# A change to a kernel

A Trainium2 kernel in raw Bass. Each change is traced through the code before it is run; then its result is given, and at the end why.

## The inputs

From the reference program:

~~~python
kernel_name = 'mk_adj_ffn_d4_adj_r2_01db31'
~~~

The reference program's inputs, by name, type and shape:

~~~text
x: float32 [2048, 128]
adj: int32 [2048, 2048]
L0_gnn_W: float32 [128, 128]
L0_gnn_a: float32 [256, 1]
L0_ffn_Wg: float32 [128, 8]
L0_ffn_bg: float32 [8]
L0_ffn_W1: float32 [8, 128, 256]
L0_ffn_b1: float32 [8, 256]
L0_ffn_W2: float32 [8, 256, 128]
L0_ffn_b2: float32 [8, 128]
L1_gnn_W: float32 [128, 128]
L1_gnn_a: float32 [256]
L1_ffn_W_in: float32 [128, 644]
L1_ffn_conv_w: float32 [384, 4]
L1_ffn_conv_b: float32 [384]
L1_ffn_dt_bias: float32 [4]
L1_ffn_A_log: float32 [4]
L1_ffn_D: float32 [4]
L1_ffn_norm_w: float32 [256]
L1_ffn_W_out: float32 [256, 128]
L1_ffn_W_lin: float32 [128, 128]
L1_ffn_b_lin: float32 [128]
L2_gnn_weight: float32 [256, 128]
L2_gnn_bias: float32 [128]
L2_ffn_Wg: float32 [8, 128]
L2_ffn_bg: float32 [8]
L2_ffn_W1: float32 [8, 512, 128]
L2_ffn_b1: float32 [8, 512]
L2_ffn_W2: float32 [8, 128, 512]
L2_ffn_b2: float32 [8, 128]
L3_gnn_W: float32 [128, 128]
L3_gnn_a: float32 [256, 1]
L3_gnn_wtrans: float32 [256, 128]
L3_ffn_W_fx: float32 [512, 128]
L3_ffn_b_fx: float32 [512]
L3_ffn_W_x: float32 [512, 128]
L3_ffn_b_x: float32 [512]
L3_ffn_W_slice: float32 [64, 64]
L3_ffn_b_slice: float32 [64]
L3_ffn_temperature: float32 [1, 8, 1, 1]
L3_ffn_hy_in_w: float32 [1168, 512]
L3_ffn_hy_conv_w: float32 [640, 3]
L3_ffn_hy_conv_b: float32 [640]
L3_ffn_hy_dt_bias: float32 [8]
L3_ffn_hy_A_log: float32 [8]
L3_ffn_hy_D: float32 [8]
L3_ffn_hy_fcD_w: float32 [8, 512]
L3_ffn_hy_norm_w: float32 [512]
L3_ffn_hy_out_w: float32 [512, 512]
L3_ffn_out_w: float32 [128, 512]
L3_ffn_out_b: float32 [128]
~~~

## The kernel

This version passes the check below. Parts that the changes do not touch are left out, as marked.

~~~python
from contextlib import ExitStack
import numpy as np
import concourse.bass as bass
from concourse import mybir
F32 = mybir.dt.float32
BF16 = mybir.dt.bfloat16
F32R = mybir.dt.float32r
I32 = mybir.dt.int32
ALU = mybir.AluOpType
ACT = mybir.ActivationFunctionType
AX = mybir.AxisListType
P = 128
N = 2048
D = 128
NT = N // P
NG = N // 512
EPS = 1e-5
SLOPE = 0.2
RISE = 1.0 - SLOPE
CLAMP = 75.0 / RISE
E = 8
HC = {"L0": 2, "L2": 4}
# ... lines 23 to 28 left out
DI = 256
NH = 4
HD = DI // NH
NS = 64
SH = 8
SG = 64
SI = 512
HYP = 2 * SI + 2 * NS + 2 * SH
STAGES = ["gnn0", "moe0", "gnn1", "mamba", "sage", "moe2", "gnn3", "slice"]
def program(nc, t, outs):
    with ExitStack() as ctx:
# ... lines 40 to 48 left out
        def later(name, count):
            return reused[name][1] + count
        def S(name):
            name = reused.get(name, (name,))[0]
            if name not in sems:
                sems[name] = ctx.enter_context(nc.semaphore(name))
            return sems[name]
        x = sb("x", [P, NT, D])
        hT = sb("hT", [P, N])
        adjT = sb("adjT", [P, NT, N], BF16)
        ps = ctx.enter_context(nc.psum_tensor("ps", [P, 8, 512], F32))
        ident = sb("ident", [P, P])
# ... lines 61 to 78 left out
        KF = sb("KF", [P, 2, NT])
# ... lines 80 to 112 left out
        comb_dram = {L: nc.dram_tensor(f"comb_{L}", [E, N], F32, kind="Internal").ap() for L in ("L0", "L2")}
# ... lines 114 to 122 left out
        y_rows = part(NT * D).rearrange("p (i d) -> p i d", d=D)
# ... lines 124 to 128 left out
        y_gated = part(2 * DI).rearrange("p (b n) -> p b n", b=2)
# ... lines 130 to 132 left out
        conv_c = [expert_in[0:NS, 1536:2048], rows[0:NS, 2 * DI:4 * DI]]
# ... lines 134 to 143 left out
        after = sb("after", [P, P])
        ones = sb("ones", [P, P])
# ... lines 146 to 167 left out
        def in_adj(n, rows=P):
            a_o[0] += n
            assert a_o[0] <= NT * N // 2
            return adj_words[0:rows, a_o[0] - n:a_o[0]]
        wx_h = expert_in[0:NS, 0:SH * D].rearrange("p (h d) -> p h d", h=SH)
        o6 = SH * D
        ws_T, bx_T = expert_in[0:NS, o6:o6 + SG], expert_in[0:NS, o6 + SG:o6 + SG + SH]
        o6 += SG + SH
        bs_b, temp_b = expert_in[:, o6:o6 + SG], expert_in[:, o6 + SG:o6 + SG + SH]
        wfx_T = in_adj(SI)
        bfx_T = in_adj(4)
        hy_in = in_adj(4 * HYP).rearrange("p (k n) -> p k n", k=4)
        hy_cw = in_adj(6 * 3).rearrange("p (q k) -> p q k", q=6)
        hy_cb = in_adj(6)
        hy_small = in_adj(4 * SH).rearrange("p (q h) -> p q h", q=4)
        hy_fcD = in_adj(4 * SH).rearrange("p (k h) -> p k h", k=4)
        hy_nw = in_adj(4)
        hy_out = in_adj(4 * SI).rearrange("p (k n) -> p k n", k=4)
        wo_T = in_adj(4 * D).rearrange("p (k d) -> p k d", k=4)
        ob_b = in_adj(D)
        logit_w = expert_in[:, 1168:1168 + SI]
        logit_c = top[:, :, :, :].rearrange("p r i e -> p (r i e)")[:, 0:SI]
        A_T = in_adj(SI)
        q_rows = in_adj(SI)
        sn_rec = in_adj(SI)
        st_T = in_adj(4 * SG).rearrange("p (k g) -> p k g", k=4)
        block_o = in_adj(4 * P).rearrange("p (k g) -> p k g", k=4)
        slice_w = in_adj(4 * D).rearrange("p (k d) -> p k d", k=4)
        hc_raw = in_adj(6 * 66).rearrange("p (q l) -> p q l", q=6)
        hc = in_adj(6 * SG).rearrange("p (q l) -> p q l", q=6)
        hc_tanh = in_adj(6 * SG).rearrange("p (q l) -> p q l", q=6)
        yg_T = in_adj(4 * SG).rearrange("p (k g) -> p k g", k=4)
        hx_rows = in_adj(SI, SG)
        hy_a = in_adj(SI, SG)
# ... lines 202 to 208 stand in the diff
        s_exp = big[:, o5 + 1024:o5 + 2560].rearrange("p (b n) -> p b n", b=3)
        s_sw = big[:, o5 + 2560:o5 + 4096].rearrange("p (b n) -> p b n", b=3)
        s_acc = big[:, o5 + 4096:o5 + 4608]
        h_all = big[:, 4 * N:5 * N].rearrange("p (i d) -> p i d", d=D)
        hz, hy_b, hy_mix = (Gf[0:SG, N + q * SI:N + (q + 1) * SI] for q in range(3))
# ... lines 214 to 217 left out
        before = sb("before", [SG, SG])
        low = sb("low", [SG, SG])
        ones_bf = sb("ones_bf", [P, P], BF16)
        c_rest = sb("c_rest", [P, SI])
        c_parts = sb("c_parts", [P, SI], BF16)
        block = ctx.enter_context(nc.Block())
        def norm_row(n, i):
            if n == 4:
                return y_rows[:, i, :]
# ... lines 227 to 241 left out
        def norm_pool(pool, n, c):
            tiles = slice(4 * c, 4 * c + 4)
            pool.wait_ge(S("mean_var"), NT * n + 4 * (c + 1))
            pool.tensor_scalar(std[:, tiles], mean_var[:, tiles, 1], EPS, None, ALU.add).then_inc(S("std"), 1)
            pool.wait_ge(S("std"), NG * n + c + 1)
            pool.tensor_tensor(rstd[:, tiles], std[:, tiles], power[:, :], ALU.pow).then_inc(S("rstd"), 1)
        def norm_std(act, n, c):
            tiles = slice(4 * c, 4 * c + 4)
            act.wait_ge(S("mean_var"), NT * n + 4 * (c + 1))
            act.activation(std[:, tiles], mean_var[:, tiles, 1], ACT.Sqrt, bias=EPS).then_inc(S("std"), 1)
# ... lines 252 to 254 left out
        def norm_vector(dve, n, c):
            tiles = slice(4 * c, 4 * c + 4)
            if not rooted_by_pool(n, c):
                dve.wait_ge(S("std"), NG * n + c + 1)
                dve.reciprocal(rstd[:, tiles], std[:, tiles]).then_inc(S("rstd"), 1)
# ... lines 260 to 266 left out
        def norm_scalar(act, n, c):
            act.wait_ge(S("shift"), NG * n + c + 1)
            norm_ring_free(act, n, c)
            for i in range(4 * c + 2, 4 * c + 4):
                act.activation(norm_row(n, i), x[:, i, :], ACT.Identity, bias=shift[:, i:i + 1],
                               scale=rstd[:, i:i + 1]).then_inc(S("h_rows_act"), 1)
        def warm(pe, bank, count):
            pe.wait_ge(S("zeros"), 1)
            for _ in range(count):
                pe.matmul(ps[:, bank, 0:256], zeros[:, 0:P], zeros[:, 0:256], start=True, stop=True)
        def norm_tensor(pe, n, c, bank):
            for i in range(4 * c, 4 * c + 4):
# ... lines 279 to 282 left out
                pe.transpose(ps[:, bank, (i % 4) * P:(i % 4 + 1) * P], norm_row(n, i), ident[:, :])\
                    .then_inc(S("h_turned"), 1)
        def norm_turned(act, n, c, bank):
            act.wait_ge(S("h_turned"), NT * n + 4 * (c + 1))
            act.copy(hT[:, c * 512:(c + 1) * 512], ps[:, bank, :]).then_inc(S("hT"), 1)
# ... lines 288 to 297 left out
        def pair(b0, c0, c1):
            return ps[:, b0:b0 + 2, 0:2 * VC].rearrange("p b (k c) -> p b k c", c=VC)[:, :, :, c0:c1]
# ... lines 300 to 313 left out
        def gat_tensor(pe, L, n):
# ... lines 315 to 337 left out
            for c in range(NG):
                if c >= 2:
                    pe.wait_ge(S("hT"), NG * n + c - 1)
                if c == NG - 1 and L != "L0":
                    warm(pe, 1, 16)
# ... lines 343 to 348 left out
            warm(pe, 0, 8)
            pe.wait_ge(S("scores"), NG * (l + 1))
            pe.transpose(ps[0:NT, 0, 0:P], scores[:, 1, :], ident[:, :]).then_inc(S("scores_turned"), 1)
# ... lines 352 to 413 left out
        def gat_scalar(act, L, n):
# ... lines 415 to 439 left out
            for s in range(PASSES[L]):
                sign = -1.0 if s else 1.0
                act.wait_ge(S("rise_at"), SEG0[L] // NG + s + 1)
                act.activation(Rcol[:, s, :], rise_at[:, s, :], ACT.Exp, bias=0.0 if s else -SHIFT,
                               scale=sign * RISE).then_inc(S("Rcol"), 1)
# ... lines 445 to 447 left out
                act.activation(F[:, s, :], s2_rel[:, s, :], ACT.Exp, scale=sign * SLOPE).then_inc(S("F"), 1)
            act.wait_ge(S("KF"), SEG0[L] // NG + PASSES[L])
            for k, c, sign in gat_segments(L):
                act.wait_ge(S("R"), k + 1)
                for j in range(NT):
                    at = NT * k + j
                    if at >= AHEAD:
                        act.wait_ge(S("weights"), at - AHEAD + 1)
                    act.activation(scaled[:, j % AHEAD, :], ps[:, 6 + k % 2, :], ACT.Identity, bias=0.0,
                                   scale=KF[:, sign, j:j + 1]).then_inc(S("scaled"), 1)
# ... lines 458 to 480 left out
        def add_rows(dve, L, c):
            tiles = slice(4 * c, 4 * c + 4)
            at = {"L0": 0, "L1": NG, "L3": 2 * NG}[L] + c + 1
            dve.wait_ge(S("att"), at)
# ... lines 485 to 490 left out
        def add_negative(dve, L, c):
# ... lines 492 to 494 left out
            at = {"L0": 0, "L3": NG}[L] + c + 1
            dve.wait_ge(S("elu"), at)
            dve.wait_ge(S("elu_sum"), at)
            dve.scalar_tensor_tensor(x[:, tiles, :], elu[:, c % 2, :, :], 1.0, x[:, tiles, :],
                                     ALU.min, ALU.add).then_inc(S("x_updates"), 1)
        def gat_vector(dve, L, n):
# ... lines 501 to 529 left out
            def weigh(k, c, sign, j):
                at = NT * k + j
                if L == "L0" and j == 0:
                    dve.wait_ge(S(f"adj_landed{c}"), 32)
                dve.wait_ge(S("scaled"), at + 1)
                if at >= SLOTS:
                    dve.wait_ge(S("weights_used"), at - SLOTS + 1)
# ... lines 537 to 539 left out
            def attend(k, c, sign):
# ... lines 541 to 549 left out
                dve.tensor_tensor(by_pair(out[:, c % 2, :, :]), pair(b0, 0, D),
                                  rowrec[:, k % 2, :].rearrange("p (b k) -> p b k", k=2).unsqueeze(3)
                                  .to_broadcast([P, 2, 2, D]), ALU.mult).then_inc(S(name), 1)
# ... lines 553 to 621 left out
        def hT_high(act, n, c):
            hT_ready(act, n, c)
            cols = slice(c * 512, (c + 1) * 512)
            act.copy(hT_parts[:, 0, cols], hT[:, cols]).then_inc(S("hT_hi"), 1)
# ... lines 626 to 683 left out
        def moe_scalar(act, L, n):
# ... lines 685 to 689 left out
            for i, e, c, k in items:
                at = base + i
                act.wait_ge(S("up"), at + 1)
                act.wait_ge(S("h_lo"), at // 2 + 1)
                act.activation(act_h[:, i % RING, :], ps[:, up_bank(i), :], ACT.Gelu if L == "L0" else ACT.Relu,
                               bias=b1_T[L][:, e * HC[L] + k:e * HC[L] + k + 1]).then_inc(S("act_h"), 1)
                if i % 2:
                    act.wait_ge(S("act_h"), at + 1 + RING)
                    act.wait_ge(S("down"), at + 1)
# ... lines 699 to 701 left out
        def moe_vector(dve, L, n):
            m, pairs, base = MOE[L], E * ITEMS[L] // 2, BASE[L]
            count = [RANK_STEPS * m]
            def step(ins):
# ... lines 706 to 747 left out
            def mix(e, c):
                at = e * NG + c
# ... lines 750 to 753 left out
                bias = b2_T[:, m, e:e + 1]
# ... lines 755 to 762 left out
                dve.wait_ge(S("prod"), MIXES[L] + at + 1)
# ... lines 764 to 822 left out
        def moe_sync(sp, L, n):
# ... lines 824 to 832 left out
            def mix(e, s):
                sp.dma_start(comb_b[:, s, :],
                             comb_dram[L][bass.ds(e, 1), :].to_broadcast([P, N])).then_inc(S(f"comb_b{s}"), 16)
# ... lines 836 to 842 left out
            sp.wait_ge(S("comb_out"), later("comb_out", 16 * (m + 1)))
# ... lines 844 to 852 left out
        PARTS = [(0, 0, P), (1, P, P), (2, 2 * P, P)]
        NQ = len(PARTS)
        HALO = 3
# ... lines 856 to 866 left out
        def mamba_tensor(pe, n):
# ... lines 868 to 872 left out
            pe.wait_ge(S("m_halved"), later("m_halved", 3))
# ... lines 874 to 879 left out
            def conv_in(g, q):
# ... lines 881 to 884 left out
                _, c0, w = PARTS[q]
# ... lines 886 to 921 left out
            pe.matmul(ps[:, 4, 64:128], ones[:, :], dts[:, 4, :], start=True, stop=True).then_inc(S("m_cum"), 1)
# ... lines 923 to 973 left out
        def mamba_scalar(act, n):
            act.wait_ge(S("mamba_loaded"), 16 * 10)
            act.activation(exp_A[:, :], small_in[:, 1, :], ACT.Exp).then_inc(S("m_expA"), 1)
            for i in range(NT):
# ... lines 978 to 980 left out
                act.activation(z_tanh[:, i % 2, :], ps[:, i % 4, 0:DI], ACT.Tanh).then_inc(S("m_z_tanh"), 1)
            act.wait_ge(S("m_dt_abs"), 1)
            act.activation(dts[:, 2, :], dts[:, 1, :], ACT.Exp, scale=-1.0).then_inc(S("m_dt_exp"), 1)
            act.wait_ge(S("m_dt_exp"), 1)
            act.activation(dts[:, 5, :], dts[:, 2, :], ACT.Ln, bias=1.0).then_inc(S("m_dt_ln"), 1)
            def seed(g, q):
                _, c0, w = PARTS[q]
                if g is not FIRST:
                    act.wait_ge(S("m_conv_tap"), g * 9 + 3 * (q + 1))
                    act.copy(conv_raw[:, q, 0:HALO], conv_raw[:, q, 512:512 + HALO]).then_inc(S("m_halo"), 1)
# ... lines 991 to 994 left out
                act.copy(conv_raw[0:w, q, HALO:HALO + 512], ps[0:w, bank, :]).then_inc(S("m_conv_raw"), 1)
                act.activation(conv[0:w, q, :], ps[0:w, bank, :], ACT.Identity, bias=conv_b[0:w, q:q + 1],
                               scale=conv_w[0:w, q, HALO:HALO + 1]).then_inc(S("m_conv_seed"), 1)
            def tanh(g, q):
                w = PARTS[q][2]
                act.wait_ge(S("m_conv_tap"), g * 9 + (9 + 3 * (q + 1)))
                act.activation(conv_tanh[0:w, q, :], conv[0:w, q, :], ACT.Tanh).then_inc(S("m_conv_tanh"), 1)
# ... lines 1002 to 1006 left out
            def rows(g):
                for i in range(4):
# ... lines 1009 to 1012 left out
                    act.copy(xb_rows[:, i, :], ps[:, 4 + i % 2, 0:DI + NS]).then_inc(S("m_rows"), 1)
# ... lines 1014 to 1022 left out
            def body(g, last):
                def copy_turned(i):
                    on_chunk(act, g, "m_yT_turned", i)
                    on_chunk(act, g, "m_out", i - 2)
                    act.copy(y_T[:, i % 2, :], ps[:, 3, 0:DI]).then_inc(S("m_yT"), 1)
                def tail(i):
# ... lines 1029 to 1032 left out
                    act.copy(y_rows[:, bass.ds(g * 4 + i, 1), :], ps[:, 3, DI:DI + D]).then_inc(S("m_y_rows"), 1)
# ... lines 1034 to 1096 left out
        def mamba_vector(dve, n):
# ... lines 1098 to 1101 left out
            dve.wait_ge(S("m_proj"), later("m_proj", 1))
            dve.memset(ones[:, :], 1.0).then_inc(S("m_clear"), 1)
# ... lines 1104 to 1125 left out
            dve.wait_ge(S("m_expA"), later("m_expA", 1))
# ... lines 1127 to 1136 left out
            def silu(g, q):
                at = min(q, NQ - 1)
                rows = slice(0, P) if q < 2 else slice((q - 2) * NS, (q - 1) * NS)
                dve.wait_ge(S("m_conv_tanh"), g * NQ + (NQ + at + 1))
# ... lines 1141 to 1171 left out
            def body(g, last):
                def heads(ap, rows, c, w):
                    return ap[0:rows, bass.ds(g * 16 + c * NH, NH)].unsqueeze(2).to_broadcast([rows, NH, w])
                for i in range(4):
# ... lines 1176 to 1180 left out
                    dve.tensor_tensor(state[:, 1 - b, :].rearrange("p (h d) -> p h d", h=NH),
                                      state[:, b, :].rearrange("p (h d) -> p h d", h=NH),
                                      heads(carry[:, 1, :], NS, i, HD), ALU.mult).then_inc(S("m_state_aged"), 1)
# ... lines 1184 to 1220 left out
            def add_outputs(g):
# ... lines 1222 to 1225 left out
                for i in range(4 * g, 4 * g + 4):
                    dve.scalar_tensor_tensor(x[:, i, :], y_rows[:, i, :], sumsq[:, i:i + 1], x[:, i, :],
# ... lines 1228 to 1232 left out
        def add_to_rows(pool, n, bias, name, loaded, count):
            hT_ready(pool, n)
            pool.wait_ge(S(loaded), 16 * count)
            pool.tensor_tensor(x[:, :, :], x[:, :, :], bias[:, :].unsqueeze(1).to_broadcast([P, NT, D]), ALU.add)\
                .then_inc(S(name), 1)
        PW = 3 * D + 1
        def sage_tensor(pe, n):
# ... lines 1240 to 1245 left out
            for c in range(NG):
                if c >= 2:
                    pe.wait_ge(S("hT"), NG * n + c - 1)
                if c == NG - 1:
                    warm(pe, 6 + c % 2, 36)
# ... lines 1251 to 1256 left out
            warm(pe, 0, 32)
# ... lines 1258 to 1277 left out
            warm(pe, 4 + (NG - 1) % 2, 12)
# ... lines 1279 to 1284 left out
        def sage_scalar(act, n):
            def second(c):
                a = slice(4 * c, 4 * c + 4)
                act.wait_ge(S("g_r"), c + 1)
                act.copy(sage_y[:, a, D:2 * D], sage_r[:, a, :]).then_inc(S("g_y2"), 1)
            for c in range(NG):
                norm_turned(act, n, c, 6 + c % 2)
            for c in range(NG):
                act.wait_ge(S("g_in"), 4 * c + 4)
                act.copy(four(sage_y[:, 4 * c:4 * c + 4, 0:D]), group_of(c)[:, :, :, 0:D]).then_inc(S("g_y1"), 1)
# ... lines 1295 to 1302 left out
        def sage_vector(dve, n):
# ... lines 1304 to 1308 left out
            def third(c):
                a = slice(4 * c, 4 * c + 4)
# ... lines 1311 to 1313 left out
            for c in range(NG):
                a = slice(4 * c, 4 * c + 4)
# ... lines 1316 to 1327 left out
            for i in range(NT):
                b, c, q = i % 2, i // 4, i % 4
                dve.wait_ge(S("g_sums"), i + 1)
                dve.reciprocal(sage_rec[:, b:b + 1], ps[:, b, 3 * D:PW]).then_inc(S("g_rec"), 1)
# ... lines 1332 to 1352 left out
        last = {name: NT + 2 for name in CHUNKS} | {
            "m_conv_in": NQ * NG, "m_diag": 2, "m_conv_raw": NQ * NG, "m_conv_seed": NQ * NG, "m_conv_tap": 9 * NG,
            "m_conv_tanh": NQ * NG, "m_conv": 4 * NG, "m_cb": NG, "m_cb_masked": NG, "m_halo": NQ * (NG - 1),
            "m_zd": NT, "m_z_tanh": NT, "m_z_gate": NT, "m_dt_raw": NT, "m_dt_bias": 2, "m_dt_abs": 1,
# ... lines 1357 to 1363 stand in the diff
            return reused[name][1] + count
        LOGITS = [0, 1, 6, 7]
        S_LOADED = 16 * 15
        HPARTS = [(0, P), (1, P), (2, P), (3, P), (4, NS), (5, NS)]
        def heads8(ap, rows, w):
            return ap.unsqueeze(2).to_broadcast([rows, SH, w])
        def by_head(ap):
            return ap.rearrange("p (h g) -> p h g", h=SH)
        def slice_weights_tensor(pe):
            pe.wait_ge(S("logits_loaded"), later("logits_loaded", 16 * 5))
            for h in range(SH):
                pe.matmul(ps[:, 4, h * SG:(h + 1) * SG], wx_h[:, h, :], ws_T, start=True, stop=True)
            for h in range(SH):
                mm = pe.matmul(ps[:, 5, h * SG:(h + 1) * SG], bx_T[:, h:h + 1].to_broadcast([NS, P]), ws_T,
                               start=True, stop=True)
            mm.then_inc(S("s_weights"), 1)
        def slice_tensor(pe, n):
# ... lines 1381 to 1393 left out
            for w in range(0, SI, 256):
# ... lines 1395 to 1397 left out
            warm(pe, 2, 26)
            for i in range(NT):
# ... lines 1400 to 1404 left out
                pe.matmul(ps[:, 4, :], h_all[:, i, :], s_sw[:, i % 3, :], start=False, stop=False,
                          skip_group_check=True).then_inc(S("s_A"), 1)
                on_tile(pe, "s_swT", i - 2)
                for k in range(4):
                    mm = pe.transpose(ps[:, 2 + i % 2, k * P:(k + 1) * P], s_sw[:, i % 3, k * P:(k + 1) * P],
# ... lines 1410 to 1425 stand in the diff
                               start=(k == 0), stop=(k == 3))
            mm.then_inc(S("y_dt_in"), 1)
            for q, w in HPARTS:
                c0 = SI + q * P if q < 4 else 2 * SI + (q - 4) * NS
# ... lines 1430 to 1436 stand in the diff
            pe.wait_ge(S("y_tdA"), after_mamba("y_tdA", 2))
            pe.wait_ge(S("s_loaded"), later("s_loaded", S_LOADED))
            pe.matmul(ps[0:SG, 4, :], after[0:SG, 0:SG], hy_tdA[:, 0, :], start=True, stop=True)\
# ... lines 1440 to 1442 left out
            pe.matmul(ps[0:SG, 2, 0:SG], hc[0:NS, 4, :], hc[0:NS, 5, :], start=True, stop=True)
            for k in range(4):
                mm = pe.matmul(ps[0:SG, 2, SG:SG + SH], hc[:, k, :], hy_fcD[:, k, :], start=(k == 0), stop=(k == 3))
            mm.then_inc(S("y_cb"), 1)
            for k in range(4):
                mm = pe.transpose(ps[0:SG, 6, k * P:(k + 1) * P], hc[:, k, :], ident[:, :])
            mm.then_inc(S("y_turned"), 1)
            warm(pe, 7, 22)
            pe.wait_ge(S("y_mix"), after_mamba("y_mix", 2))
            pe.wait_ge(S("y_rows"), after_mamba("y_rows", 1))
            for h in range(SH):
# ... lines 1454 to 1465 stand in the diff
                    mm = pe.matmul(ps[:, 3, c * SG:(c + 1) * SG], hy_out[:, k, c * P:(c + 1) * P], yg_T[:, k, :],
                                   start=(k == 0), stop=(k == 3))
            mm.then_inc(S("y_o"), 1)
            warm(pe, 2, 7)
            pe.wait_ge(S("y_block"), after_mamba("y_block", 3))
            for c in range(4):
                mm = pe.matmul(ps[:, 2, c * P:(c + 1) * P], block_o[:, c, :], wo_T[:, c, :], start=True, stop=True)
            mm.then_inc(S("y_q"), 1)
            pe.wait_ge(S("y_slice_w"), after_mamba("y_slice_w", 1))
            for c in range(NG):
                for i in range(4):
                    at = (4 * c + i) * P
                    for k in range(4):
                        mm = pe.matmul(ps[:, 4 + c, i * P:(i + 1) * P], sw_T[:, k, at:at + P], slice_w[:, k, :],
                                       start=(k == 0), stop=(k == 3))
                mm.then_inc(S("s_mixed"), 1)
        def slice_scalar(act, n):
# ... lines 1483 to 1488 left out
            for i in range(NT):
# ... lines 1490 to 1494 left out
                if i == 4:
                    act.wait_ge(S("x_updates"), need["slice"])
                act.copy(sw_T[:, :, i * P:(i + 1) * P],
                         ps[:, 2 + i % 2, :].rearrange("p (k n) -> p k n", k=4)).then_inc(S("s_swT"), 1)
                if i == 5:
# ... lines 1500 to 1505 stand in the diff
            act.activation(hy_small[0:SG, 1, :], hy_small[0:SG, 1, :], ACT.Exp).then_inc(S("y_exp"), 1)
            act.wait_ge(S("y_exp"), after_mamba("y_exp", 2))
            act.activation(hy_dt[:, 3, :], hy_dt[:, 2, :], ACT.Ln, bias=1.0).then_inc(S("y_ln"), 1)
# ... lines 1509 to 1518 stand in the diff
            for s in range(2):
                act.wait_ge(S("y_spans"), after_mamba("y_spans", s + 1))
                act.activation(hy_dec[:, s, :], ps[0:SG, 4 + s, :], ACT.Exp).then_inc(S("y_dec"), 1)
            act.wait_ge(S("y_turned"), after_mamba("y_turned", 1))
# ... lines 1523 to 1537 stand in the diff
                on_tile(pool, "s_rec", i)
                on_tile(pool, "s_turned", i - 3)
                if i >= 3:
                    pool.wait_ge(S("s_acc"), max(1, i - 3))
                pool.tensor_tensor(by_head(s_sw[:, i % 3, :]), by_head(s_exp[:, i % 3, :]),
                                   heads8(s_rec[:, i % 2, :], P, SG), ALU.mult).then_inc(S("s_sw"), 1)
                if i:
                    on_tile(pool, "s_sw", i)
                    if i > 1:
                        pool.wait_ge(S("s_acc"), i - 1)
                    pool.tensor_tensor(s_acc, s_sw[:, 0, :] if i == 1 else s_acc, s_sw[:, i % 3, :], ALU.add)\
                        .then_inc(S("s_acc"), 1)
            pool.wait_ge(S("s_loaded"), later("s_loaded", S_LOADED))
            pool.tensor_tensor(x[:, :, :], x[:, :, :], ob_b.unsqueeze(1).to_broadcast([P, NT, D]), ALU.add)\
                .then_inc(S("s_x_bias"), 1)
        def slice_weights_vector(dve, step):
            if step == 0:
                dve.wait_ge(S("logits_loaded"), later("logits_loaded", 16 * 5))
# ... lines 1556 to 1562 stand in the diff
                dve.wait_ge(S("s_weights"), later("s_weights", 1))
                dve.wait_ge(S("s_temp"), later("s_temp", 2))
                dve.tensor_tensor(by_head(logit_w), by_head(ps[:, 4, :]), heads8(temp_b, P, SG), ALU.mult)\
                    .then_inc(S("s_logit_w"), 1)
                dve.tensor_tensor(by_head(logit_c), by_head(ps[:, 5, :]), bs_b.unsqueeze(1).to_broadcast([P, SH, SG]),
                                  ALU.add).then_inc(S("s_bias_sum"), 1)
            if step == 2:
# ... lines 1570 to 1583 left out
        def slice_vector(dve, n):
# ... lines 1585 to 1596 left out
            for i in range(NT):
# ... lines 1598 to 1606 left out
                dve.reciprocal(s_rec[:, b, :], s_sum[:, b, :]).then_inc(S("s_rec"), 1)
# ... lines 1608 to 1612 left out
                if i == 3:
                    norm_stats(dve, n, NG - 1)
                if i == 5:
                    norm_vector(dve, n, NG - 1)
# ... lines 1617 to 1638 stand in the diff
            dve.tensor_tensor(two(hy_dt[:, 0, :]), two(ps[0:SG, 1, 0:2 * SH]),
                              hy_small[0:SG, 0, :].unsqueeze(1).to_broadcast([SG, 2, SH]), ALU.add)\
                .then_inc(S("y_dt"), 1)
            dve.wait_ge(S("y_dt"), after_mamba("y_dt", 1))
            dve.scalar_tensor_tensor(hy_dt[:, 1, :], hy_dt[:, 0, :], -1.0, hy_dt[:, 0, :], ALU.mult, ALU.max)\
                .then_inc(S("y_dt_abs"), 1)
            dve.wait_ge(S("y_ln"), after_mamba("y_ln", 1))
# ... lines 1646 to 1649 left out
            dve.scalar_tensor_tensor(two(hy_dt[:, 5, :]), two(hy_dt[:, 4, :]), -1.0,
                                     hy_small[0:SG, 1, :].unsqueeze(1).to_broadcast([SG, 2, SH]),
                                     ALU.mult, ALU.mult).then_inc(S("y_dt"), 1)
            dve.wait_ge(S("y_dt"), after_mamba("y_dt", 3))
            dve.tensor_scalar(hy_dt[:, 5, :], hy_dt[:, 5, :], -1.0e4, None, ALU.max).then_inc(S("y_dt"), 1)
            dve.wait_ge(S("y_dt"), after_mamba("y_dt", 4))
            for s, m in enumerate((tri[0:SG, 0:SG], low[:, :])):
                dve.tensor_tensor(by_head(hy_tdA[:, s, :]), m.unsqueeze(1).to_broadcast([SG, SH, SG]),
# ... lines 1658 to 1672 stand in the diff
            dve.scalar_tensor_tensor(hc[:, 0:4, :], hc_tanh[:, 0:4, :], 1.0, hc[:, 0:4, :], ALU.add, ALU.mult)\
                .then_inc(S("y_conv"), 1)
            dve.wait_ge(S("y_tanh"), after_mamba("y_tanh", 2))
            dve.scalar_tensor_tensor(hc[0:NS, 4:6, :], hc_tanh[0:NS, 4:6, :], 1.0, hc[0:NS, 4:6, :],
                                     ALU.add, ALU.mult).then_inc(S("y_conv"), 1)
# ... lines 1678 to 1680 left out
            for s, m in enumerate((tri[0:SG, 0:SG], low[:, :])):
                dve.tensor_tensor(hy_cbm[:, s, :], ps[0:SG, 2, 0:SG], m, ALU.mult).then_inc(S("y_cbm"), 1)
            dve.tensor_tensor(hy_fD, ps[0:SG, 2, SG:SG + SH], hy_small[0:SG, 2, :], ALU.add).then_inc(S("y_fD"), 1)
            dve.wait_ge(S("y_cbm"), after_mamba("y_cbm", 2))
            for s in range(2):
                d3 = by_head(hy_dec[:, s, :])
                dve.wait_ge(S("y_dec"), after_mamba("y_dec", s + 1))
                dve.tensor_tensor(d3, d3, hy_cbm[:, s, :].unsqueeze(1).to_broadcast([SG, SH, SG]), ALU.mult)\
# ... lines 1689 to 1691 left out
            dve.tensor_tensor(m3[:, :, 1:SG], by_head(hy_dec[:, 0, :])[:, :, 0:SG - 1],
                              heads8(hy_dt[:, 4, 0:SH], SG, SG - 1), ALU.mult).then_inc(S("y_mix"), 1)
# ... lines 1694 to 1697 left out
            dve.wait_ge(S("y_mix"), after_mamba("y_mix", 1))
            dve.tensor_tensor(m3[:, :, 0:SG - 1], m3[:, :, 0:SG - 1], d1[:, :, 1:SG], ALU.add)\
                .then_inc(S("y_mix"), 1)
            dve.wait_ge(S("y_rows"), after_mamba("y_rows", 1))
            dve.wait_ge(S("y_fD"), after_mamba("y_fD", 1))
            dve.tensor_tensor(by_head(hy_b), by_head(hx_rows), heads8(hy_fD, SG, SG), ALU.mult).then_inc(S("y_t"), 1)
            dve.wait_ge(S("y_y"), after_mamba("y_y", 1))
            dve.wait_ge(S("y_t"), after_mamba("y_t", 1))
            dve.tensor_tensor(hy_b, hy_b, ps[0:SG, 7, :], ALU.add).then_inc(S("y_t"), 1)
# ... lines 1707 to 1727 stand in the diff
                dve.scalar_tensor_tensor(x[:, 4 * c:4 * c + 4, :], ps[:, 4 + c, :].rearrange("p (i d) -> p i d", d=D),
                                         -1.0, x[:, 4 * c:4 * c + 4, :], ALU.add, ALU.add)\
                    .then_inc(S("x_updates"), 1)
        def slice_sync(sp, before_x):
# ... lines 1732 to 1737 left out
            for dst, name in ((wfx_T, "L3_wfxT"), (bfx_T, "L3_bfxT"), (hy_cw, "L3_cw"), (hy_cb, "L3_cb"),
                              (hy_fcD, "L3_fcDT"), (hy_nw, "L3_nwT"), (before[:, :], "before"), (low[:, :], "low"),
                              (wo_T, "L3_woT"), (hy_out, "L3_hyoutT"), (hy_in, "L3_hyinT")):
                sp.dma_start(dst, t[name]).then_inc(S("s_loaded"), 16)
            for dst, name in ((hy_small[:, 0, :], "L3_ffn_hy_dt_bias"), (hy_small[:, 1, :], "L3_ffn_hy_A_log"),
                              (hy_small[:, 2, :], "L3_ffn_hy_D"), (ob_b, "L3_ffn_out_b")):
                sp.dma_start(dst, t[name].partition_broadcast(P)).then_inc(S("s_loaded"), 16)
        NORMS = {"gnn0": 0, "moe0": 1, "gnn1": 2, "mamba": 3, "sage": 4, "moe2": 5, "gnn3": 6, "slice": 7}
        UPDATES = {"gnn0": 4, "moe0": 4, "gnn1": 4, "mamba": NT, "sage": NT, "moe2": 4, "gnn3": 4, "slice": 4}
# ... lines 1747 to 1755 left out
        def _(pool):
# ... lines 1757 to 1762 left out
            for c in range(NG):
                for q in range(2):
                    js, cols = slice(8 * q, 8 * q + 8), slice(c * 512, (c + 1) * 512)
                    pool.dma_start(adjT[:, js, cols], adj_rows[:, js, cols]).then_inc(S(f"adj_landed{c}"), 16)
            for s in STAGES:
                if s[:3] == "moe":
                    moe_pool(pool, "L" + s[3], NORMS[s], need["moe0" if s == "moe0" else "sage"])
                if s == "mamba":
                    pool.wait_ge(S("mamba_loaded"), 16 * 10)
                    pool.wait_ge(S("x_updates"), need["gnn1"])
                    for q in range(2):
                        pool.tensor_tensor(skip_diag[:, q, :].rearrange("p (h d) -> p h d", h=2),
                                           ident[:, :].rearrange("p (h d) -> p h d", h=2),
                                           small_in[:, 2, 2 * q:2 * q + 2].unsqueeze(2).to_broadcast([P, 2, HD]),
# ... lines 1777 to 1779 left out
                if s == "slice":
# ... lines 1781 to 1784 left out
        def _(sp):
            sp.dma_start(gat_pack[:, :], t["gat_pack"]).then_inc(S("gat_loaded"), 16)
            x_in = t["x"].rearrange("(i p) d -> p i d", p=P)
            for c in range(NG):
                sp.dma_start(x[:, 4 * c:4 * c + 4, :], x_in[:, 4 * c:4 * c + 4, :]).then_inc(S(f"x_in{c}"), 16)
                if c == 0:
                    sp.dma_start(ident[:, :], t["ident"]).then_inc(S("gat_loaded"), 16)
            sp.dma_start(first[:, :], t["first"].partition_broadcast(P)).then_inc(S("moe_loaded"), 16)
            for m, L in enumerate(("L0", "L2")):
# ... lines 1794 to 1797 left out
            for dst, name in ((tri, "tri"), (after, "after"), (win_x, "L1_win_x"), (win_zd, "L1_win_zd"),
                              (conv_w, "L1_conv_w"), (conv_b, "L1_conv_b"), (wout_T, "L1_wout_T"),
                              (w_lin, "L1_W_lin"), (norm_w, "L1_norm_w")):
                sp.dma_start(dst[tuple([slice(None)] * len(dst.shape))], t[name]).then_inc(S("mamba_loaded"), 16)
# ... lines 1802 to 1805 left out
            for s in STAGES:
# ... lines 1807 to 1810 left out
                if s == "slice":
                    slice_sync(sp, need[s])
            sp.wait_ge(S("moe_loaded"), 16 * 9)
            parts = NG if STAGES[-1] == "slice" else 1
            for c in range(parts):
                sp.wait_ge(S("x_updates"), x_total - parts + c + 1)
                tiles = slice(c * NT // parts, (c + 1) * NT // parts)
                sp.dma_start(outs[0].rearrange("(i p) d -> p i d", p=P)[:, tiles, :], x[:, tiles, :])\
                    .then_inc(S("stored"), 16)
            sp.wait_ge(S("stored"), later("stored", 16 * parts))
        @block.vector
        def _(dve):
            for s in STAGES:
# ... lines 1824 to 1829 left out
                if s == "slice":
# ... lines 1831 to 1834 left out
        def _(act):
            for s in STAGES:
# ... lines 1837 to 1844 left out
                if s == "slice":
                    slice_scalar(act, NORMS[s])
        @block.tensor
        def _(pe):
            gat_setup_tensor(pe)
            for s in STAGES:
# ... lines 1851 to 1856 left out
                if s == "slice":
# ... lines 1858 to 1860 left out
def kernel(**inputs):
# ... lines 1862 to 1886 left out
    for q, c0, w in ((0, 0, P), (1, P, P), (2, 2 * P, P)):
# ... lines 1888 to 1903 left out
    for q in range(6):
        c0, w = (q * P, P) if q < 4 else (SI + (q - 4) * NS, NS)
# ... lines 1906 to 1926 left out
~~~

## The check

Each version is built for the chip and then run in the instruction-level simulator with its race detector on. The run must end, and the outputs must be finite and agree with the reference within bounds. A version can fail by a data race, a semaphore race, a deadlock, NaN or inf, wrong values, a read of memory that it has not written, or a refusal by the build. The simulator fills memory that was never written with NaN and refuses most reads of bytes that still belong to an earlier tile.

## Change 1, to the kernel above

~~~diff
--- before.py
+++ after.py
@@ -202,7 +202,12 @@
         hy_cbm = in_adj(2 * SG, SG).rearrange("p (s l) -> p s l", s=2)
         hy_dt = in_adj(6 * 2 * SH, SG).rearrange("p (q h) -> p q h", q=6)
         hy_fD = in_adj(SH, SG)
-        hy_ss = in_adj(2, SG)
+        hy_ss = in_adj(1, SG)
+        twice = in_adj(P, SG)
+        halves = in_adj(192)
+        y_root = in_adj(2)
+        norms, n_rec, n_bias = (ap.rearrange("p (k g) -> p k g", k=4)
+                                for ap in (ps[:, 5, 0:256], sn_rec[:, 0:256], q_rows[:, 0:256]))
         sw_T = big[:, 0:4 * N].rearrange("p (k n) -> p k n", k=4)
         o5 = 5 * N + 1024
         s_logit = big[:, o5:o5 + 1024].rearrange("p (b n) -> p b n", b=2)
@@ -1357,7 +1362,7 @@
             "m_dt_exp": 1, "m_dt_ln": 1, "m_dA": 1, "m_cum": 1, "m_carry": 1, "m_y_a": NT, "m_state_aged": NT}
         signals = """
             y_A_min y_block y_cb y_cbm y_clear y_conv y_conv_in y_dec y_dec_cb y_dt y_dt_abs y_dt_in y_exp
-            y_fD y_gT y_gT_w y_gated y_halved y_ln y_mix y_normed y_o y_q y_raw y_rms y_rows y_slice_w
+            y_fD y_gT y_gT_w y_gated y_halved y_ln y_mix y_ss_up y_o y_q y_raw y_rms y_rows y_slice_w
             y_spans y_ss y_t y_tanh y_tap y_tdA y_turned y_y y_z y_z_in y_z_tanh""".split()
         reused.update({y: (m, last[m]) for y, m in zip(signals, sorted(last), strict=False)})
         def after_mamba(name, count):
@@ -1410,16 +1415,19 @@
                                       ident[:, :])
                 mm.then_inc(S("s_turned"), 1)
             pe.wait_ge(S("s_acc"), NT - 1)
-            pe.wait_ge(S("s_zeroed"), 1)
-            pe.matmul(ps[:, 5, :], ones[:, :], s_acc, start=True, stop=True).then_inc(S("s_norm"), 1)
-            warm(pe, 6, 38)
+            pe.wait_ge(S("s_zeroed"), 3)
+            by_half = s_acc.rearrange("p (k s g) -> p k s g", k=4, s=2)
+            for s in range(2):
+                mm = pe.matmul(ps[:, 5, 0:256], halves[:, 64 - 64 * s:192 - 64 * s], by_half[:, :, s, :],
+                               start=(s == 0), stop=(s == 1))
+            mm.then_inc(S("s_norm"), 1)
             pe.wait_ge(S("s_AT"), later("s_AT", 1))
             for k in range(4):
                 mm = pe.matmul(ps[:, 6, k * P:(k + 1) * P], wfx_T[:, k * P:(k + 1) * P], A_T[:, k * P:(k + 1) * P],
                                start=True, stop=True)
             mm.then_inc(S("s_st"), 1)
             warm(pe, 1, 18)
-            pe.wait_ge(S("s_stT"), later("s_stT", 8))
+            pe.wait_ge(S("s_stT"), later("s_stT", 1))
             pe.wait_ge(S("s_swT"), NT)
             for k in range(4):
                 mm = pe.matmul(ps[0:SG, 1, 0:2 * SH], st_T[:, k, :], hy_in[:, k, SI * 2 + 2 * NS:HYP],
@@ -1430,7 +1438,8 @@
                 for k in range(4):
                     mm = pe.matmul(ps[0:w, 3, q * SG:(q + 1) * SG], hy_in[:, k, c0:c0 + w], st_T[:, k, :],
                                    start=(k == 0), stop=(k == 3))
-            mm.then_inc(S("y_conv_in"), 1)
+                if q in (3, 5):
+                    mm.then_inc(S("y_conv_in"), 1)
             for k in range(4):
                 mm = pe.matmul(ps[0:SG, 0, :], st_T[:, k, :], hy_in[:, k, 0:SI], start=(k == 0), stop=(k == 3))
             mm.then_inc(S("y_z_in"), 1)
@@ -1454,12 +1463,15 @@
                 mm = pe.matmul(ps[0:SG, 7, h * SG:(h + 1) * SG], hy_mix[:, h * SG:(h + 1) * SG],
                                hx_rows[:, h * SG:(h + 1) * SG], start=True, stop=True)
             mm.then_inc(S("y_y"), 1)
-            warm(pe, 1, 34)
-            pe.wait_ge(S("y_normed"), after_mamba("y_normed", 1))
+            warm(pe, 1, 10)
+            pe.wait_ge(S("y_gated"), after_mamba("y_gated", 1))
             for k in range(4):
                 mm = pe.transpose(ps[:, 1, k * SG:(k + 1) * SG], hy_a[:, k * P:(k + 1) * P], ident[0:SG, 0:SG])
             mm.then_inc(S("y_gT"), 1)
-            warm(pe, 3, 7)
+            pe.wait_ge(S("y_ss"), after_mamba("y_ss", 1))
+            pe.wait_ge(S("y_halved"), after_mamba("y_halved", 4))
+            pe.matmul(ps[:, 7, 0:1], twice, hy_ss, start=True, stop=True).then_inc(S("y_ss_up"), 1)
+            warm(pe, 3, 4)
             pe.wait_ge(S("y_gT_w"), after_mamba("y_gT_w", 4))
             for c in range(4):
                 for k in range(4):
@@ -1500,6 +1512,8 @@
                     norm_scalar(act, n, NG - 1)
                 if i == 7:
                     norm_turned(act, n, NG - 1, 5)
+            act.wait_ge(S("s_A"), NT)
+            act.copy(A_T, ps[:, 4, :]).then_inc(S("s_AT"), 1)
             act.wait_ge(S("y_dt_abs"), after_mamba("y_dt_abs", 1))
             act.activation(hy_dt[:, 2, :], hy_dt[:, 1, :], ACT.Exp, scale=-1.0).then_inc(S("y_exp"), 1)
             act.wait_ge(S("y_A_min"), after_mamba("y_A_min", 1))
@@ -1509,10 +1523,12 @@
             act.wait_ge(S("y_conv_in"), after_mamba("y_conv_in", 1))
             act.wait_ge(S("y_clear"), after_mamba("y_clear", 2))
             act.copy(hc_raw[:, 0:4, 2:66], ps[:, 3, 0:256].rearrange("p (q l) -> p q l", q=4)).then_inc(S("y_raw"), 1)
+            act.wait_ge(S("y_conv_in"), after_mamba("y_conv_in", 2))
             act.copy(hc_raw[0:NS, 4:6, 2:66], ps[0:NS, 3, 256:384].rearrange("p (q l) -> p q l", q=2))\
                 .then_inc(S("y_raw"), 1)
+            act.wait_ge(S("y_tap"), after_mamba("y_tap", 12))
+            act.activation(hc_tanh[:, 0:4, :], hc[:, 0:4, :], ACT.Tanh).then_inc(S("y_tanh"), 1)
             act.wait_ge(S("y_tap"), after_mamba("y_tap", 18))
-            act.activation(hc_tanh[:, 0:4, :], hc[:, 0:4, :], ACT.Tanh).then_inc(S("y_tanh"), 1)
             act.activation(hc_tanh[0:NS, 4:6, :], hc[0:NS, 4:6, :], ACT.Tanh).then_inc(S("y_tanh"), 1)
             act.wait_ge(S("y_z_in"), after_mamba("y_z_in", 1))
             act.activation(hz, ps[0:SG, 0, :], ACT.Tanh, scale=0.5).then_inc(S("y_z_tanh"), 1)
@@ -1523,15 +1539,23 @@
             act.copy(hx_rows, ps[0:SG, 6, :]).then_inc(S("y_rows"), 1)
             act.wait_ge(S("y_gated"), after_mamba("y_gated", 1))
             act.activation(hy_b, hy_a, ACT.Square, scale=0.5, accum_out=hy_ss[:, 0:1]).then_inc(S("y_ss"), 1)
-            act.wait_ge(S("y_ss"), after_mamba("y_ss", 1))
-            act.activation(hy_ss[:, 0:1], hy_ss[:, 0:1], ACT.Sqrt, scale=1.0 / SI, bias=EPS).then_inc(S("y_rms"), 1)
+            act.wait_ge(S("y_ss_up"), after_mamba("y_ss_up", 1))
+            act.activation(y_root[:, 0:1], ps[:, 7, 0:1], ACT.Sqrt, scale=1.0 / SI, bias=EPS).then_inc(S("y_rms"), 1)
+            act.wait_ge(S("y_o"), after_mamba("y_o", 1))
+            act.wait_ge(S("y_block"), after_mamba("y_block", 1))
+            act.copy(block_o[64:128, :, SG:2 * SG], ps[64:128, 3, 0:256].rearrange("p (k g) -> p k g", k=4))\
+                .then_inc(S("y_block"), 1)
+            act.wait_ge(S("y_t"), after_mamba("y_t", 3))
             act.wait_ge(S("y_q"), after_mamba("y_q", 1))
-            act.copy(slice_w.rearrange("p k d -> p (k d)"), ps[:, 2, :]).then_inc(S("y_slice_w"), 1)
+            act.activation(slice_w.rearrange("p k d -> p (k d)"), ps[:, 2, :], ACT.Identity, bias=0.0,
+                           scale=y_root[:, 1:2]).then_inc(S("y_slice_w"), 1)
         def slice_pool(pool, n):
             pool.wait_ge(S("weights_used"), NT * (SEG0["L3"] + 2 * NG))
             pool.memset(block_o[:, :, :], 0.0).then_inc(S("y_block"), 1)
             pool.memset(hc_raw[:, :, :], 0.0).then_inc(S("y_clear"), 1)
             pool.memset(hy_mix, 0.0).then_inc(S("y_clear"), 1)
+            for at, one in ((0, 0.0), (64, 1.0), (128, 0.0)):
+                pool.memset(halves[:, at:at + 64], one).then_inc(S("s_zeroed"), 1)
             for i in range(NT):
                 if i == 5:
                     norm_pool(pool, n, NG - 1)
@@ -1556,7 +1580,6 @@
                 dve.tensor_scalar(temp_b, temp_b, 1e-6, None, ALU.max).then_inc(S("s_temp"), 1)
                 dve.memset(ones_bf[:, :], 1.0).then_inc(S("s_c_parts"), 1)
                 dve.memset(c_parts[:, :], 0.0).then_inc(S("s_c_parts"), 1)
-                dve.memset(ones[:, :], 1.0).then_inc(S("s_zeroed"), 1)
                 dve.wait_ge(S("s_temp"), later("s_temp", 1))
                 dve.reciprocal(temp_b, temp_b).then_inc(S("s_temp"), 1)
             if step == 1:
@@ -1617,22 +1640,23 @@
             dve.wait_ge(S("s_loaded"), later("s_loaded", S_LOADED))
             dve.tensor_scalar(hy_cw, hy_cw, 0.5, None, ALU.mult).then_inc(S("y_halved"), 1)
             dve.tensor_scalar(hy_cb, hy_cb, 0.5, None, ALU.mult).then_inc(S("y_halved"), 1)
+            for s in range(2):
+                dve.tensor_copy(twice[:, s * SG:(s + 1) * SG], ident[0:SG, 0:SG]).then_inc(S("y_halved"), 1)
             dve.tensor_scalar(hy_small[:, 1, :], hy_small[:, 1, :], 88.0, None, ALU.min).then_inc(S("y_A_min"), 1)
             dve.wait_ge(S("s_norm"), later("s_norm", 1))
-            dve.tensor_scalar(sn_rec, ps[:, 5, :], 1e-5, None, ALU.add).then_inc(S("s_q"), 1)
+            dve.tensor_scalar(n_rec, norms, 1e-5, None, ALU.add).then_inc(S("s_q"), 1)
             dve.wait_ge(S("s_q"), later("s_q", 1))
-            dve.reciprocal(sn_rec, sn_rec).then_inc(S("s_q"), 1)
-            dve.wait_ge(S("s_q"), later("s_q", 2))
-            dve.tensor_tensor(A_T, ps[:, 4, :], sn_rec, ALU.mult).then_inc(S("s_AT"), 1)
-            dve.tensor_tensor(q_rows, ps[:, 5, :], sn_rec, ALU.mult).then_inc(S("s_q"), 1)
+            dve.reciprocal(n_rec, n_rec).then_inc(S("s_q"), 1)
+            dve.tensor_tensor(n_bias, norms, bfx_T.unsqueeze(2).to_broadcast([P, 4, SG]), ALU.mult)\
+                .then_inc(S("s_q"), 1)
             dve.wait_ge(S("s_st"), later("s_st", 1))
             dve.wait_ge(S("s_q"), later("s_q", 3))
-            for k in range(4):
-                for s in range(2):
-                    r = slice(s * 64, s * 64 + 64)
-                    c0 = k * P + s * SG
-                    dve.scalar_tensor_tensor(st_T[r, k, :], q_rows[r, c0:c0 + SG], bfx_T[r, k:k + 1],
-                                             ps[r, 6, c0:c0 + SG], ALU.mult, ALU.add).then_inc(S("s_stT"), 1)
+            by_half = ps[:, 6, :].rearrange("p (k s g) -> p k s g", k=4, s=2)
+            for s in range(2):
+                r = slice(s * 64, s * 64 + 64)
+                dve.tensor_tensor(n_bias[r], n_bias[r], by_half[r, :, s, :], ALU.add).then_inc(S("s_q"), 1)
+            dve.wait_ge(S("s_q"), later("s_q", 5))
+            dve.tensor_tensor(st_T, n_bias, n_rec, ALU.mult).then_inc(S("s_stT"), 1)
             dve.wait_ge(S("y_dt_in"), after_mamba("y_dt_in", 1))
             def two(ap):
                 return ap.rearrange("p (s h) -> p s h", s=2)
@@ -1658,15 +1682,16 @@
                                   heads8(hy_dt[:, 5, s * SH:(s + 1) * SH], SG, SG), ALU.mult).then_inc(S("y_tdA"), 1)
             dve.wait_ge(S("y_clear"), after_mamba("y_clear", 2))
             dve.wait_ge(S("y_halved"), after_mamba("y_halved", 2))
-            for k in (2, 0, 1):
-                at = {2: 0, 0: 6, 1: 12}[k]
-                for q, w in HPARTS:
+            for kind, parts, at0 in ((0, HPARTS[0:4], 0), (1, HPARTS[4:6], 12)):
+              for step, k in enumerate((2, 0, 1)):
+                for q, w in parts:
+                    at = at0 + (step - 1) * len(parts) + q - 4 * kind + 1
                     if k == 2:
-                        dve.wait_ge(S("y_raw"), after_mamba("y_raw", 1 if q < 4 else 2))
+                        dve.wait_ge(S("y_raw"), after_mamba("y_raw", kind + 1))
                         dve.tensor_scalar(hc[0:w, q, :], hc_raw[0:w, q, 2:66], hy_cw[0:w, q, 2:3], hy_cb[0:w, q:q + 1],
                                           ALU.mult, ALU.add).then_inc(S("y_tap"), 1)
                     else:
-                        dve.wait_ge(S("y_tap"), after_mamba("y_tap", at + q - 5))
+                        dve.wait_ge(S("y_tap"), after_mamba("y_tap", at))
                         dve.scalar_tensor_tensor(hc[0:w, q, :], hc_raw[0:w, q, k:k + 64], hy_cw[0:w, q, k:k + 1],
                                                  hc[0:w, q, :], ALU.mult, ALU.add).then_inc(S("y_tap"), 1)
             dve.wait_ge(S("y_tanh"), after_mamba("y_tanh", 1))
@@ -1707,21 +1732,16 @@
             dve.wait_ge(S("y_t"), after_mamba("y_t", 2))
             dve.wait_ge(S("y_z"), after_mamba("y_z", 1))
             dve.tensor_tensor(hy_a, hy_b, hz, ALU.mult).then_inc(S("y_gated"), 1)
-            dve.wait_ge(S("y_rms"), after_mamba("y_rms", 1))
-            dve.reciprocal(hy_ss[:, 1:2], hy_ss[:, 0:1]).then_inc(S("y_t"), 1)
-            dve.wait_ge(S("y_t"), after_mamba("y_t", 3))
-            dve.wait_ge(S("y_gated"), after_mamba("y_gated", 1))
-            dve.tensor_scalar(hy_a, hy_a, hy_ss[:, 1:2], 0.5, ALU.mult, ALU.mult).then_inc(S("y_normed"), 1)
             dve.wait_ge(S("y_gT"), after_mamba("y_gT", 1))
             for k in range(4):
-                dve.tensor_scalar(yg_T[:, k, :], ps[:, 1, k * SG:(k + 1) * SG], hy_nw[:, k:k + 1], None, ALU.mult)\
+                dve.tensor_scalar(yg_T[:, k, :], ps[:, 1, k * SG:(k + 1) * SG], hy_nw[:, k:k + 1], 0.5, ALU.mult, ALU.mult)\
                     .then_inc(S("y_gT_w"), 1)
+            dve.wait_ge(S("y_rms"), after_mamba("y_rms", 1))
+            dve.reciprocal(y_root[:, 1:2], y_root[:, 0:1]).then_inc(S("y_t"), 1)
             dve.wait_ge(S("y_o"), after_mamba("y_o", 1))
             dve.wait_ge(S("y_block"), after_mamba("y_block", 1))
-            for s in range(2):
-                r = slice(s * 64, s * 64 + 64)
-                dve.tensor_copy(block_o[r, :, s * SG:(s + 1) * SG],
-                                ps[r, 3, 0:256].rearrange("p (k g) -> p k g", k=4)).then_inc(S("y_block"), 1)
+            dve.tensor_copy(block_o[0:64, :, 0:SG], ps[0:64, 3, 0:256].rearrange("p (k g) -> p k g", k=4))\
+                .then_inc(S("y_block"), 1)
             dve.wait_ge(S("s_x_bias"), later("s_x_bias", 1))
             for c in range(NG):
                 dve.wait_ge(S("s_mixed"), later("s_mixed", c + 1))
~~~

### Trace

1. Hunks in order.
 - Allocation: `hy_ss` shrinks to one word. `twice`, `halves` and `y_root` are added in the adjacency area. `norms` views bank 5, and `n_rec`/`n_bias` view `sn_rec`/`q_rows`.
 - Signals: `y_ss_up` takes the list position of `y_normed`.
 - PE: `s_norm` becomes two matmuls into bank 5, 256 columns. `warm(pe, 6, 38)` goes. `s_stT` is awaited at 1. `y_conv_in` fires at q 3 and q 5. Transposes wait on `y_gated`. A new matmul writes bank 7.
 - ACT: copies bank 4 to `A_T`, splits the raw and tanh waits, takes the root from bank 7, copies half of `block_o`, and scales `slice_w`.
 - Pool: three memsets of `halves`.
 - DVE: loses the `ones` memset, gains `twice`, reorders the normalisation and the taps, and drops the `hy_a` scaling.

2. Space. `in_adj` words add up as follows: 7968 through `ob_b`, 9504 through `sn_rec`, 10784 through `slice_w`, 11948 through `hc_tanh`, 13228 through `hy_a`, and 13783 through `y_root`. The assert allows 16384, so it holds.

3. Does renaming one signal shift the others? `zip(signals, sorted(last))` pairs by position and the position is kept. Every other pairing is unchanged.

4. `s_norm` values. `halves` holds 0 in 0:64, 1 in 64:128 and 0 in 128:192. For s=0 the slice is 64:192, so output partitions 0..63 get ones. For s=1 it is 0:128, so partitions 64..127 get ones. The moving operand is `by_half[:, :, s, :]`, 4×64 = 256 elements against 256 output columns. The first matmul starts and the second accumulates, so each half holds the column sums of head 2k+s. PE waits for `s_zeroed` 3. Only the three pool memsets are printed as its source, and the pool waits for `weights_used` before overwriting adjacency. `ones` keeps the 1.0 of mamba's memset, and no printed slice line reads it now.

5. Does dividing later keep the value? Before: wfxᵀ(A/(n+1e-5)) + bfx·n/(n+1e-5). Now: (wfxᵀA + n·bfx)/(n+1e-5). These are equal. Rows r = 64s take `by_half[r, :, s, :]` of bank 6, matching the old `c0 = k * P + s * SG`. `s_q` counts: add 1, reciprocal 2, bias 3, halves 4 and 5. The waits at 1, 3 and 5 fit. Each DVE instruction has at most one PSUM input. `bfx_T` is covered by the `s_loaded` wait above. `st_T` increments once and PE waits for 1.

6. `A_T` on ACT. The wait is `s_A` at NT, one increment per tile on the matmul into bank 4. The Trainium skill's tensor-engine page says matmuls complete in program order, so the last increment covers the accumulation. PE waits `s_AT` before reading. Can ACT and PE block each other? ACT's tile loop ends before this wait, and PE's tile 15 needs nothing that ACT does after its own loop. No cycle.

7. Taps. For kind 0, step 1, q=0 the wait is 0+0+0+1 = 1. Step 2, q=0 gives 5, the step-1 write of q 0. Step 2, q=3 gives 8. For kind 1, step 1, q=4 gives 13, and step 2, q=5 gives 16, which is step 1 of q 5. Totals are 12 then 18, matching ACT's two tanh waits. DVE waits `y_raw` 2 for kind 1, and ACT issues that copy before its tap wait, so this order does not stall.

8. `y_conv_in` at 1. ACT then reads `ps[:, 3, 0:256]` while PE goes on to q=4 and q=5, writing `ps[0:64, 3, 256:384]`. Bytes are disjoint, but bank 3 and quadrants 0 and 1 are shared. The Trainium skill's PSUM page calls such an overlap a collision on the chip. Nothing printed orders the two accesses. Does the passing kernel do likewise? Mamba's `copy_turned` reads `ps[:, 3, 0:DI]` and `tail` reads `ps[:, 3, DI:DI + D]`, filled by PE at other moments. Two separate helpers, with a wait for `m_out` at i-2, suggest PE writing one part while ACT reads the other. The PE lines are left out, so this is an indication only. The suspicion remains open. If the detector compares whole banks this is fault B; if it compares bytes it is clean.

9. The deferred RMS scale. Row g of `hy_a` was multiplied by 0.5/rms. Now `yg_T` gets `hy_nw`·0.5, and bank 2 has output partition s·64+g. `twice` has the identity in both halves, so `ps[m, 7, 0]` = ss[m mod 64]. The root and reciprocal give 1/rms on the matching partition, and no bias sits between. The value is preserved.

10. Ordering there. `twice` is written as `y_halved` 3 and 4, and PE waits 4. DVE's wait for 2 still covers the first two. PE writes bank 7 after `y_gated`, which follows DVE's read of `ps[0:SG, 7, :]`. `hy_b` is rewritten by Square only after `y_gated`. The reciprocal is `y_t` 3, after 1 and 2, and ACT waits 3. Later PE rewrites bank 7 only after `y_slice_w`.

11. `block_o`. Pool's memset gives 1, and both copies wait for 1, so neither can meet that wait. PE waits 3. DVE covers partitions 0:64 with columns 0:64, ACT covers 64:128 with 64:128. Both read bank 3, but in different quadrants, which the PSUM page permits.

12. Cycle check at the tail: `y_gated` → transposes → `y_gT` → DVE `y_gT_w`. In parallel `y_ss` → `y_ss_up` → `y_rms` → reciprocal, then `y_o` → both copies → `y_q` → `slice_w`. DVE issues `y_gT_w` before waiting for `y_rms`, and PE issues `y_ss_up` before waiting for `y_gT_w`. It is acyclic.

13. Weighing. Arithmetic, counts, space and liveness close. The riskiest new access is ACT's early read of bank 3 beside PE's q 4 and 5. Only the disjoint columns 0:256 against 256:384 separate them, plus the hint that mamba shares bank 3 in the same way. The forecast is a narrow pass, with a bank conflict as the chief alternative.

Verdict before the run: it passes the check (chance of passing: 60 in 100).

### Result

The version failed with a data race.

~~~text
RaceCondition: Single-core race (core 0)
READ(adjT) without proper synchronization with prior op WRITE(adjT) that updates bias_loaded to 32, but this READ only waited on bias_loaded >= 16. The prior op is SDMA packets on HWDGE queue of SP (qSPDynamicHW) engines 0,1,2,3,4,5,6,7,8,9,10,11,12,13,14,15 (#83 on engine 0).
Prior Instruction I-756 :  SP DMACopy wait:S[x_updates]>=52 out=[dt.float32@adjT_set:[[16384, 128], [1, 512]]] in=[dt.float32@in_L3_wfxT_set:[[512, 128], [1, 512]]] queue=qSPDynamicHW mode=Copy oob_is_err=True cce_op=AluOpType.bypass single_packet=False ant_dge_precooked=True  update:S[bias_loaded]+=16
Current Instruction I-11111 :  PE Matmult wait:S[g_r]>=5 out=[dt.float32@ps_set+3072:[[4096, 128], [1, 128]]] in=[dt.float32@adjT_set+7968:[[16384, 128], [1, 128]], dt.float32@adjT_set:[[16384, 128], [1, 128]]] start_tensor_calc=True stop_tensor_calc=True tile_size=(128, 128) tile_position=(0, 0) 
~~~

## Trying a fix

The message names the SP DMA that writes `L3_wfxT` into `adjT` (I-756, taking `bias_loaded` to 32) and a PE matmul (I-11111) that reads `adjT` having waited on `bias_loaded` only to 16. The reader is the `s_st` matmul, with `wfx_T` at offset 0 and `A_T` at 7968; its last wait prints as `g_r` >= 5. So `s_loaded` evidently reuses `bias_loaded`, and `s_AT` reuses `g_r`. Before, DVE waited for all of `s_loaded`, then wrote `A_T` and raised `s_AT`, so PE's wait also covered the weights. The added `act.copy(A_T, ps[:, 4, :])` waits only for `s_A`, so `s_AT` says nothing of the loads. Here PE waits for the full `S_LOADED` count itself, because it is the reader and ACT's copy touches no loaded data. The other printed readers stay covered, among them `bfx_T` by DVE's wait, `hy_in` through `s_stT`, and `wo_T` by PE's later wait.

~~~diff
--- before.py
+++ after.py
@@ -1423,4 +1423,5 @@
             mm.then_inc(S("s_norm"), 1)
             pe.wait_ge(S("s_AT"), later("s_AT", 1))
+            pe.wait_ge(S("s_loaded"), later("s_loaded", S_LOADED))
             for k in range(4):
                 mm = pe.matmul(ps[:, 6, k * P:(k + 1) * P], wfx_T[:, k * P:(k + 1) * P], A_T[:, k * P:(k + 1) * P],
~~~

The full count puts every load of that group, `wfx_T` included, before the PE read. The same count is already awaited by DVE, by Pool and later by PE, and no printed load in the group waits for this matmul, so no cycle appears. No space or signal count changes. The remaining risk is a fault hidden behind this one, chiefly ACT's read of bank 3 beside the matmuls for q 4 and 5, whose bytes are disjoint. A pass is likelier than not. Chance of passing: 77 in 100.

The patched version failed with a data race.

~~~text
PsumBankConflict: PSUM bank conflict (core 0): Activation READ(ps) and the earlier PE WRITE(ps) both use PSUM bank 3, partitions 0-31, and nothing orders them: the earlier instruction is PE instruction #3662 and engine Activation is only synchronized with PE instructions through #3654. Two engines may not access one 2048-byte PSUM bank within the same 32-partition quadrant at the same time, reads included and whether or not their bytes overlap (here partitions 0-63 on PE and 0-127 on Activation): the bank is one single-ported RAM per partition and the hardware does not arbitrate. On trn2 the NEFF runs to completion and NRT reports TRAINIUM_NC_ERROR_TYPE_PSUM_COLLISION (NRT_EXEC_COMPLETED_WITH_ERR, code 1004), a colliding read can return corrupted data and a colliding Activation or DVE write is mostly dropped; measured for every pairing of a PE write, an Activation read or write and a DVE read or write in one block, clean across quadrants and across banks. Order the two with a semaphore wait, or put them on different banks. (neuron-cc's scheduler fences such pairs, in a pass concourse
~~~

### A second try, on top of the first

The first fault is gone: the run gets past the `wfx_T` read and meets one that it hid, which step 8 suspected. ACT's read spans partitions 0-127, so it is the copy of `ps[:, 3, 0:256]`, released by `y_conv_in` 1 after q 3. PE is known only through #3654; q 4 and q 5 make eight more matmuls, up to #3662, into bank 3, partitions 0-63. The added early increment at q 3 opened that overlap, and disjoint columns do not help. The early start is wanted, so q 4 and q 5 need another bank. Bank 2 serves: PE has waited for `s_swT` at NT, ACT's last copy from it, and PE's next printed write there, `y_cb`, reads `hc`, which follows the second raw copy. Only that copy reads the moved columns. The message is cut after "a pass concourse".

~~~diff
--- before.py
+++ after.py
@@ -1438,5 +1438,5 @@
                 c0 = SI + q * P if q < 4 else 2 * SI + (q - 4) * NS
                 for k in range(4):
-                    mm = pe.matmul(ps[0:w, 3, q * SG:(q + 1) * SG], hy_in[:, k, c0:c0 + w], st_T[:, k, :],
+                    mm = pe.matmul(ps[0:w, 3 - q // 4, q * SG:(q + 1) * SG], hy_in[:, k, c0:c0 + w], st_T[:, k, :],
                                    start=(k == 0), stop=(k == 3))
                 if q in (3, 5):
@@ -1526,5 +1526,5 @@
             act.copy(hc_raw[:, 0:4, 2:66], ps[:, 3, 0:256].rearrange("p (q l) -> p q l", q=4)).then_inc(S("y_raw"), 1)
             act.wait_ge(S("y_conv_in"), after_mamba("y_conv_in", 2))
-            act.copy(hc_raw[0:NS, 4:6, 2:66], ps[0:NS, 3, 256:384].rearrange("p (q l) -> p q l", q=2))\
+            act.copy(hc_raw[0:NS, 4:6, 2:66], ps[0:NS, 2, 256:384].rearrange("p (q l) -> p q l", q=2))\
                 .then_inc(S("y_raw"), 1)
             act.wait_ge(S("y_tap"), after_mamba("y_tap", 12))
~~~

`3 - q // 4` keeps q 0 to 3 in bank 3 and puts q 4 and 5 in bank 2, where ACT now reads the same columns 256:384 after `y_conv_in` 2. No count or SBUF total changes. The later halves of bank 3 for DVE and ACT lie in different quadrants. Left-out lines around the spans might use bank 2, though they probably hold only the second span and a wait. A further hidden conflict is possible; a pass is clearly likelier. Chance of passing: 84 in 100.

The patched version passed the check.

The run confirms both edits together: no race or bank conflict is reported and the values agree, though the patched version was not run on a chip. The added wait had already removed the load race in the first try. Both faults are cured, and the early `y_conv_in` is kept. PE now waits for all 15 loads where `wfx_T` is one, since they share a semaphore. That left-out lines leave bank 2 free was a guess, which the run bears out. ACT's last tile copy from bank 2 is tile 14's, as tile 15 uses bank 3; the wait for `s_swT` at NT covers both.

## Why change 1 failed

A wait proves only what its producer had finished or had itself waited for. Before the change, DVE's own `s_loaded` wait stood ahead of the `A_T` write, so PE got the weights' order along with `s_AT`. The Trainium skill's DMA page gives the rule for loads: the data has landed only once the full increment is seen. A chip could read stale weights (not run).

The second fault falls under the skill's PSUM page: two engines may not use one bank within the same quadrant at the same time, disjoint columns included. Before the change the only `y_conv_in` increment followed q 5, so ACT's copies came after every matmul of the group.

The trace in hindsight. Step 6 fell short by an omission. It wrote, truly, "PE waits `s_AT` before reading" and checked only `A_T`, although the same matmul takes `wfx_T[:, k * P:(k + 1) * P]` as its other operand. Step 5 checked the `s_loaded` wait for `bfx_T` on DVE, but never asked whether it still reached PE, whose own printed wait comes only after `y_tdA`.

Step 8 found the second fault exactly, then left it open on an analogy with mamba, and step 13 counted that towards a pass. The PSUM page it cites settles the chip's side even at disjoint columns, and the first try's run showed that the check compares whole banks within a quadrant. That was the step's fault B. The patched version keeps q 4 and 5 in bank 2.

The space total of 13783 in step 2 recounts correctly.

To carry over. When a semaphore's producer moves to another engine, list every operand of the instructions behind that wait, and check which loads the old producer had waited for on their behalf. When an increment is moved earlier, check which PSUM banks and quadrants the producer still writes after it.
